# A change to a kernel

A Trainium2 kernel in raw Bass. Each change is traced through the code before it is run; then its result is given, and at the end why.

## The inputs

From the reference program:

~~~python
kernel_name = 'mk_conv_seq_d2_conv_nchw1024_r2_0e93b4'
~~~

The reference program's inputs, by name, type and shape:

~~~text
x: float32 [16, 512, 32, 32]
L0_conv_w1: float32 [32, 64, 144]
L0_conv_b1: float32 [2048]
L0_conv_w2: float32 [32, 16, 64]
L0_conv_b2: float32 [512]
L1_conv_theta_w: float32 [128, 512]
L1_conv_theta_b: float32 [128]
L1_conv_phi_w: float32 [128, 512]
L1_conv_phi_b: float32 [128]
L1_conv_g_w: float32 [128, 512]
L1_conv_g_b: float32 [128]
L1_conv_w_w: float32 [512, 128]
L1_conv_w_b: float32 [512]
L1_conv_bn_gamma: float32 [512]
L1_conv_bn_beta: float32 [512]
L1_conv_bn_mean: float32 [512]
L1_conv_bn_var: float32 [512]
~~~

## The kernel

This version passes the check below. Parts that the changes do not touch are left out, as marked.

~~~python
import concourse.bass as bass
from concourse import mybir
from contextlib import ExitStack
F32 = mybir.dt.float32
F32R = mybir.dt.float32r
ALU = mybir.AluOpType
ACT = mybir.ActivationFunctionType
AX = mybir.AxisListType
P = 128
BATCH, CHANNELS, SIDE = 16, 512, 32
PIXELS = SIDE * SIDE
PITCH = SIDE + 2
PADDED = PITCH * PITCH
BLOCKS = CHANNELS // P
HALF = PIXELS // 2
HALF_ROWS = SIDE // 2
HIDDEN, MODEL_CH, WINDOW = 64, 16, 144
MODELS = 32
GROUPS = BLOCKS
PAIRS = 4
SLOTS = 2 * GROUPS
GROUP_CHUNKS = 9
SHIFTS = [(0, 0)] + [(r, c) for r in (-1, 0, 1) for c in (-1, 0, 1) if (r, c) != (0, 0)]
QBLOCKS = PIXELS // P
QUARTER = 2 * P
QUARTERS = PIXELS // QUARTER
BN_EPS = 1e-5
def conv_attention(nc, x, w1_rows, w2_t, proj_t, ww, per_channel, out):
    with ExitStack() as ctx:
        def sb(name, shape, dt=F32):
            return ctx.enter_context(nc.sbuf_tensor(name, shape, dt))
        def sem(name):
            return ctx.enter_context(nc.semaphore(name))
        xp = sb("xp", [P, BLOCKS, PADDED])
        xp_hi = sb("xp_hi", [P, BLOCKS, PADDED], F32R)
        xp_lo = sb("xp_lo", [P, BLOCKS, PADDED], F32R)
# ... lines 37 to 42 left out
        w_mid_hi = sb("w_mid_hi", [P, GROUPS, PAIRS, P], F32R)
        w_mid_lo = sb("w_mid_lo", [P, GROUPS, PAIRS, P], F32R)
        w2s = sb("w2s", [P, GROUPS * PAIRS, 2 * MODEL_CH])
        wp_hi = sb("wp_hi", [P, 3, BLOCKS, P], F32R)
        wp_lo = sb("wp_lo", [P, 3, BLOCKS, P], F32R)
        ww_hi = sb("ww_hi", [P, CHANNELS], F32R)
        ww_lo = sb("ww_lo", [P, CHANNELS], F32R)
# ... lines 50 to 53 left out
        probs = sb("probs", [P, 2, PIXELS])
# ... lines 55 to 58 left out
        ident = sb("ident", [P, P])
# ... lines 60 to 64 left out
        bn_a = sb("bn_a", [P, BLOCKS])
        bn_b = sb("bn_b", [P, BLOCKS])
        neg_max = sb("neg_max", [P, 2])
        row_sum = sb("row_sum", [P, 2])
        row_inv = sb("row_inv", [P, 2])
        hidden_halves = hidden[:, :, :].rearrange("p q n -> p (q n)").rearrange("p (s n) -> p s n", s=2)
        stage = [probs[:, 0, :], probs[:, 1, :], hidden_halves[:, 0, :], hidden_halves[:, 0, :]]
        g_t = hidden_halves[:, 1, :]
        mid_raw = x1[:, 0:2, :].rearrange("p k n -> p (k n)").rearrange("p (g q m) -> p g q m", g=GROUPS, q=PAIRS)
        wp_raw = x1[:, 2:4, :].rearrange("p k n -> p (k n)")[:, 0:3 * BLOCKS * P].rearrange(
            "p (w k o) -> p w k o", w=3, k=BLOCKS)
        ww_raw = x1[:, 3, PIXELS - BLOCKS * P:PIXELS].rearrange("p (k o) -> p k o", k=BLOCKS)
        ps = ctx.enter_context(nc.psum_tensor("ps", [P, 8, HALF], F32))
        BANK_T, BANK_Y, BANK_Z = 4, 6, 7
        score_banks = [ps[:, 0:2, :], ps[:, 2:4, :]]
        def padded(t, k):
            return t[:, k, :].rearrange("p (h w) -> p h w", w=PITCH)
        def shifted(t, chunk, half):
            dr, dc = SHIFTS[chunk // BLOCKS]
            r0 = 1 + dr + HALF_ROWS * half
            return padded(t, chunk % BLOCKS)[:, r0:r0 + HALF_ROWS, 1 + dc:1 + dc + SIDE]
        def inside(t, k):
            return padded(t, k)[:, 1:1 + SIDE, 1:1 + SIDE]
        w_mid_loaded = sem("w_mid_loaded")
        w_l0_loaded = sem("w_l0_loaded")
        w_l1_loaded = sem("w_l1_loaded")
        borders_zero = sem("borders_zero")
        weights_zero = sem("weights_zero")
        ident_zero = sem("ident_zero")
        ident_ready = sem("ident_ready")
        w_mid_rounded = sem("w_mid_rounded")
        w_mid_split = sem("w_mid_split")
        wp_rounded = sem("wp_rounded")
# ... lines 98 to 102 left out
        ww_transposed = sem("ww_transposed")
        ww_rounded = sem("ww_rounded")
        ww_split = sem("ww_split")
        x_loaded = [sem("x_loaded_0"), sem("x_loaded_1"), sem("x_loaded_23")]
        xp_copied = sem("xp_copied")
        xp_rounded = sem("xp_rounded")
        xp_split = sem("xp_split")
        hidden_summed = sem("hidden_summed")
        hidden_ready = sem("hidden_ready")
        dx_summed = sem("dx_summed")
# ... lines 113 to 116 left out
        proj_biased = sem("proj_biased")
        tp_split = sem("tp_split")
        scored = sem("scored")
        max_found = sem("max_found")
        exp_done = sem("exp_done")
# ... lines 122 to 130 left out
        out_added = sem("out_added")
        stored = [sem("stored_0"), sem("stored_1")]
        TH, PH, G = 0, 1, 2
        T_PER = 2 * (QBLOCKS + 1)
        block = ctx.enter_context(nc.Block())
        @block.sync
        def _(sp):
            def load_x(n, k):
                sp.dma_start(stage[k], x[n, k * P:(k + 1) * P, :]).then_inc(x_loaded[min(k, 2)], 16)
            def load_first_blocks(n):
                sp.wait_ge(transposed, (n - 1) * T_PER)
                load_x(n, 0)
                load_x(n, 1)
# ... lines 144 to 147 left out
            def batch(n, has_next, has_second):
                if has_next:
                    sp.wait_ge(dx_summed, n * SLOTS + SLOTS)
                    load_x(n + 1, 2)
                    sp.wait_ge(xp_copied, (n + 1) * BLOCKS + 3)
                    load_x(n + 1, 3)
                for j in range(QUARTERS):
                    store_quarter(n, j)
                if has_second:
                    load_first_blocks(n + 2)
            load_x(0, 0)
            load_x(0, 1)
            load_x(0, 2)
            rows = w1_rows.rearrange("(g r) d -> r g d", g=GROUPS)
            sp.wait_ge(weights_zero, 1)
            for q in range(PAIRS):
                at, cut = 2 * P * q, 32 * q + 16
                sp.dma_start(mid_raw[0:cut, :, q, 0:HIDDEN], rows[at + P:at + P + cut]).then_inc(w_mid_loaded, 16)
                sp.dma_start(mid_raw[cut:P, :, q, HIDDEN:P], rows[at + P + cut:at + 2 * P]).then_inc(w_mid_loaded, 16)
            sp.wait_ge(xp_copied, 3)
            load_x(0, 3)
            for q in range(PAIRS):
                at = 2 * P * q
                sp.dma_start(w_first[32 * q:P, :, q, :], rows[at + 32 * q:at + P]).then_inc(w_l0_loaded, 16)
                sp.dma_start(w_last[0:32 * q + 32, :, q, :],
                             rows[at + 2 * P:at + 2 * P + 32 * q + 32]).then_inc(w_l0_loaded, 16)
# ... lines 174 to 189 left out
        W_MID_DMAS, W_L0_DMAS, W_L1_DMAS = 2 * PAIRS, 2 * PAIRS + 3, 4
        @block.tensor
        def _(pe):
            mm = nc.tensor.matmul
            def hidden_mid(n, s, q):
                half, grp = divmod(s, GROUPS)
                chunk = GROUP_CHUNKS * grp + 2 * q + 1
                if s > 0:
                    pe.wait_ge(hidden_ready, (n * SLOTS + s - 1) * PAIRS + q + 1)
                if s == 0 and q == 0:
                    pe.wait_ge(xp_split, n * BLOCKS + BLOCKS)
                mid_hi, mid_lo = w_mid_hi[:, grp, q, :], w_mid_lo[:, grp, q, :]
                for i, (w, image) in enumerate(((mid_hi, xp_hi), (mid_hi, xp_lo), (mid_lo, xp_hi))):
                    mm(ps[:, q, :], w, shifted(image, chunk, half), start=(i == 0), stop=False, skip_group_check=True)
            def hidden_ends(n, s, q):
                half, grp = divmod(s, GROUPS)
                chunk = GROUP_CHUNKS * grp + 2 * q
                mm(ps[0:HIDDEN, q, :], w_first[:, grp, q, :], shifted(xp, chunk, half), start=False, stop=True,
                   skip_group_check=True)
                mm(ps[HIDDEN:P, q, :], w_last[:, grp, q, :], shifted(xp, chunk + 2, half), start=False, stop=True,
                   skip_group_check=True).then_inc(hidden_summed, 1)
            def dx(n, s):
                pe.wait_ge(hidden_ready, n * SLOTS * PAIRS + (s + 1) * PAIRS)
                if s > 0:
                    pe.wait_ge(x1_ready, n * SLOTS + s)
                elif not (isinstance(n, int) and n == 0):
                    pe.wait_ge(out_added, n * 8)
                for q in range(PAIRS):
                    last = mm(ps[32 * q:32 * q + 32, BANK_Z, :], w2s[:, (s % GROUPS) * PAIRS + q, :],
                              hidden[:, q, :], start=True, stop=True)
                last.then_inc(dx_summed, 1)
            def project(n, half, w):
                bank = ps[:, BANK_T + (half * 3 + w) % 2, :]
                if w == TH:
                    pe.wait_ge(x1_split, n * SLOTS + GROUPS * (half + 1))
                step = half * 3 + w
                if step == 2 or step == 3:
                    pe.wait_ge(tp_split, n * 4 + step - 1)
                elif step == 4:
                    pe.wait_ge(proj_biased, n * 6 + 3)
                elif step == 5:
                    pe.wait_ge(tp_split, n * 4 + 3)
                cols = slice(half * HALF, (half + 1) * HALF)
                for k in range(BLOCKS):
                    mm(bank, wp_hi[:, w, k, :], x1_hi[:, k, cols], start=(k == 0), stop=False)
                    mm(bank, wp_hi[:, w, k, :], x1_lo[:, k, cols], start=False, stop=False)
                    last = mm(bank, wp_lo[:, w, k, :], x1_hi[:, k, cols], start=False, stop=(k == BLOCKS - 1))
                last.then_inc(projected, 1)
            def scores(n, i):
                if i == 0:
                    pe.wait_ge(tp_split, n * 4 + 4)
                if i >= 2:
                    pe.wait_ge(exp_done, n * QBLOCKS + i - 1)
                rows = slice(i * P, (i + 1) * P)
                for half in range(2):
                    bank, cols = ps[:, 2 * (i % 2) + half, :], slice(half * HALF, (half + 1) * HALF)
                    mm(bank, tp_hi[:, TH, rows], tp_hi[:, PH, cols], start=True, stop=False)
                    mm(bank, tp_hi[:, TH, rows], tp_lo[:, PH, cols], start=False, stop=False)
                    last = mm(bank, tp_lo[:, TH, rows], tp_hi[:, PH, cols], start=False, stop=True)
                last.then_inc(scored, 1)
            def transpose(n, tau):
                for u in range(2):
                    if tau == 0:
                        pe.wait_ge(proj_biased, n * 6 + 6)
                        src = g_t
                        if u == 0:
                            pe.wait_ge(tp_split, n * 4 + 4)
                    else:
                        if u == 0:
                            pe.wait_ge(normalized, n * QBLOCKS + tau)
                        pe.wait_ge(t_split, n * T_PER + 2 * (tau - 1) + u + 1)
                        src = probs[:, (tau - 1) % 2, :]
                    for v in range(4):
                        c = (4 * u + v) * P
                        last = nc.tensor.transpose(ps[:, BANK_T + u, v * P:(v + 1) * P], src[:, c:c + P], ident[:, :])
                    last.then_inc(transposed, 1)
# ... lines 266 to 276 left out
            def output(n, j, v):
                if v == 0:
                    pe.wait_ge(y_split, n * QUARTERS + j + 1)
                if j > 0 or v > 0:
                    pe.wait_ge(out_added, n * 8 + 2 * j + v)
                for e in range(2):
                    c = slice((2 * v + e) * P, (2 * v + e + 1) * P)
                    bank = ps[:, BANK_Z, e * QUARTER:(e + 1) * QUARTER]
                    mm(bank, ww_hi[:, c], y_hi[:, :], start=True, stop=False)
                    mm(bank, ww_hi[:, c], y_lo[:, :], start=False, stop=False)
                    last = mm(bank, ww_lo[:, c], y_hi[:, :], start=False, stop=True)
                last.then_inc(z_summed, 1)
            def image_slots(n, first_slot):
                for s in range(first_slot, SLOTS):
                    for q in range(PAIRS):
                        hidden_mid(n, s, q)
                    hidden_ends(n, s, 0)
                    dx(n, s - 1)
                    for q in range(1, PAIRS):
                        hidden_ends(n, s, q)
            def batch(n, has_next):
                project(n, 0, TH)
                dx(n, SLOTS - 1)
                project(n, 0, PH)
                project(n, 0, G)
                project(n, 1, TH)
                project(n, 1, PH)
                scores(n, 0)
                project(n, 1, G)
                scores(n, 1)
# ... lines 307 to 336 left out
                output(n, QUARTERS - 1, 0)
                output(n, QUARTERS - 1, 1)
                if has_next:
                    image_slots(n + 1, 1)
            pe.wait_ge(ident_ready, 1)
            pe.wait_ge(w_mid_split, 1)
            pe.wait_ge(w_l0_loaded, 16 * W_L0_DMAS)
            for q in range(PAIRS):
                hidden_mid(0, 0, q)
            for q in range(PAIRS):
                hidden_ends(0, 0, q)
            pe.wait_ge(ww_scaled, BLOCKS)
            for k in range(BLOCKS):
                last = nc.tensor.transpose(ps[:, BANK_T, k * P:(k + 1) * P], ww_raw[:, k, :], ident[:, :])
            last.then_inc(ww_transposed, 1)
            image_slots(0, 1)
            pe.wait_ge(wp_split, 1)
            pe.wait_ge(ww_split, 1)
            with pe.Fori(0, BATCH - 1) as n:
                batch(n, True)
            batch(BATCH - 1, False)
        @block.scalar
        def _(act):
            activation = nc.scalar.activation
            def relu(n, s, q):
                act.wait_ge(hidden_summed, n * SLOTS * PAIRS + s * PAIRS + q + 1)
                if q == 0 and s > 0:
                    act.wait_ge(dx_summed, n * SLOTS + s)
                grp = s % GROUPS
                activation(hidden[:, q, :], ps[:, q, :], ACT.Relu,
                           bias=b1s[:, grp * PAIRS + q:grp * PAIRS + q + 1]).then_inc(hidden_ready, 1)
            def round_x1(n, s):
                half, grp = divmod(s, GROUPS)
                act.wait_ge(x1_ready, n * SLOTS + s + 1)
                cols = slice(half * HALF, (half + 1) * HALF)
                nc.scalar.copy(x1_hi[:, grp, cols], x1[:, grp, cols]).then_inc(x1_rounded, 1)
            def bias_projection(n, half, w):
                step = half * 3 + w
                act.wait_ge(projected, n * 6 + step + 1)
                cols = slice(half * HALF, (half + 1) * HALF)
                if step == G:
                    act.wait_ge(dx_summed, n * SLOTS + SLOTS)
                dst = g_t[:, cols] if w == G else tp_hi[:, w, cols]
                activation(dst, ps[:, BANK_T + step % 2, :], ACT.Identity,
                           bias=pbs[:, w:w + 1]).then_inc(proj_biased, 1)
            def exp_rows(n, i):
                act.wait_ge(max_found, n * QBLOCKS + i + 1)
                if i < 2:
                    act.wait_ge(xp_copied, last_x_copied(n, i))
                else:
                    act.wait_ge(transposed, n * T_PER + 2 * i)
                activation(probs[:, i % 2, :], score_banks[i % 2], ACT.Exp, bias=neg_max[:, i % 2:i % 2 + 1],
                           accum_out=row_sum[:, i % 2:i % 2 + 1]).then_inc(exp_done, 1)
            def last_x_copied(n, i):
                return (n + 1) * BLOCKS + i + 1 if not (isinstance(n, int) and n == BATCH - 1) else BATCH * BLOCKS
            def round_transposed(n, tau):
                for u in range(2):
                    act.wait_ge(transposed, n * T_PER + 2 * tau + u + 1)
                    src = ps[:, BANK_T + u, :].rearrange("p (m n) -> p m n", m=4)
                    if tau == 0:
                        dst = g_hi[:, 4 * u:4 * u + 4, :]
                    else:
                        if u == 0 and tau >= 3 and tau % 2 == 1:
                            act.wait_ge(y_summed, n * QUARTERS + (tau - 1) // 2)
                        c = (tau - 1) % 2 * P
                        dst = pt_hi[:, 4 * u:4 * u + 4, c:c + P]
                    nc.scalar.copy(dst, src).then_inc(t_rounded, 1)
            def round_y(n, j):
                act.wait_ge(y_summed, n * QUARTERS + j + 1)
                if j > 0:
                    act.wait_ge(z_summed, n * 8 + 2 * j)
                nc.scalar.copy(y_hi[:, :], ps[:, BANK_Y, 0:QUARTER]).then_inc(y_rounded, 1)
            def round_image(n, k):
                act.wait_ge(xp_copied, n * BLOCKS + k + 1)
                nc.scalar.copy(xp_hi[:, k, :], xp[:, k, :]).then_inc(xp_rounded, 1)
            def image_slots(n, first_slot):
                for s in range(first_slot, SLOTS):
                    relu(n, s, 0)
                    round_x1(n, s - 1)
                    for q in range(1, PAIRS):
                        relu(n, s, q)
            def batch(n, has_next):
                bias_projection(n, 0, TH)
                round_x1(n, SLOTS - 1)
                if has_next:
                    round_image(n + 1, 0)
                bias_projection(n, 0, PH)
                if has_next:
                    round_image(n + 1, 1)
                bias_projection(n, 0, G)
                bias_projection(n, 1, TH)
                bias_projection(n, 1, PH)
                if has_next:
                    round_image(n + 1, 2)
                bias_projection(n, 1, G)
                exp_rows(n, 0)
                exp_rows(n, 1)
                round_transposed(n, 0)
                for i in range(QBLOCKS):
                    j = i // 2
                    if i % 2 == 0 and j > 0:
                        round_y(n, j - 1)
                    round_transposed(n, i + 1)
                    if i + 2 < QBLOCKS:
                        exp_rows(n, i + 2)
                    if has_next and i == 0:
                        round_image(n + 1, 3)
                if has_next:
                    relu(n + 1, 0, 0)
                    relu(n + 1, 0, 1)
                round_y(n, QUARTERS - 1)
                if has_next:
                    relu(n + 1, 0, 2)
                    relu(n + 1, 0, 3)
                    image_slots(n + 1, 1)
            act.wait_ge(w_mid_loaded, 16 * W_MID_DMAS)
            nc.scalar.copy(w_mid_hi[:, :, :, :], mid_raw).then_inc(w_mid_rounded, 1)
            for k in range(BLOCKS):
                round_image(0, k)
            act.wait_ge(w_l1_loaded, 16 * W_L1_DMAS)
            nc.scalar.copy(wp_hi[:, :, :, :], wp_raw).then_inc(wp_rounded, 1)
            act.wait_ge(w_l0_loaded, 16 * W_L0_DMAS)
            for q in range(PAIRS):
                relu(0, 0, q)
            act.wait_ge(var_ready, 1)
            nc.scalar.sqrt(bn_b[:, :], bn_a[:, :]).then_inc(std_ready, 1)
            act.wait_ge(ww_transposed, 1)
            nc.scalar.copy(ww_hi[:, :], ps[:, BANK_T, :]).then_inc(ww_rounded, 1)
            image_slots(0, 1)
            nc.scalar.preload_act_table(ACT.Exp)
            with act.Fori(0, BATCH - 1) as n:
                batch(n, True)
            batch(BATCH - 1, False)
        @block.vector
        def _(dve):
            stt = nc.vector.scalar_tensor_tensor
            def sum_x1(n, s):
                half, grp = divmod(s, GROUPS)
                dve.wait_ge(dx_summed, n * SLOTS + s + 1)
                image = inside(xp, grp)[:, half * HALF_ROWS:(half + 1) * HALF_ROWS, :]
                stt(out=x1[:, grp, half * HALF:(half + 1) * HALF].rearrange("p (h w) -> p h w", w=SIDE),
                    in0=ps[:, BANK_Z, :].rearrange("p (h w) -> p h w", w=SIDE), scalar=b2s[:, grp:grp + 1],
                    in1=image, op0=ALU.add, op1=ALU.add).then_inc(x1_ready, 1)
            def split_x1(n, s):
                half, grp = divmod(s, GROUPS)
                cols = slice(half * HALF, (half + 1) * HALF)
                dve.wait_ge(x1_rounded, n * SLOTS + s + 1)
                nc.vector.tensor_tensor(x1_lo[:, grp, cols], x1[:, grp, cols], x1_hi[:, grp, cols].bitcast(F32),
                                        ALU.subtract).then_inc(x1_split, 1)
            def split_projection(n, half, w):
                step = half * 3 + w
                dve.wait_ge(proj_biased, n * 6 + step + 1)
                cols = slice(half * HALF, (half + 1) * HALF)
                stt(out=tp_lo[:, w, cols], in0=ps[:, BANK_T + step % 2, :], scalar=pbs[:, w:w + 1],
                    in1=tp_hi[:, w, cols].bitcast(F32), op0=ALU.add, op1=ALU.subtract).then_inc(tp_split, 1)
            def copy_image(n, k):
                dve.wait_ge(x_loaded[min(k, 2)], (n + 1) * 16 if k < 2 else (n * 2 + k - 1) * 16)
                nc.vector.tensor_copy(inside(xp, k), stage[k].rearrange("p (h w) -> p h w", w=SIDE)
                                      ).then_inc(xp_copied, 1)
            def find_max(n, i):
                dve.wait_ge(scored, n * QBLOCKS + i + 1)
                nc.vector.tensor_reduce(neg_max[:, i % 2:i % 2 + 1], score_banks[i % 2], op=ALU.max, axis=AX.XY,
                                        negate=True).then_inc(max_found, 1)
            def invert_sum(n, i):
                e = slice(i % 2, i % 2 + 1)
                dve.wait_ge(exp_done, n * QBLOCKS + i + 1)
                nc.vector.reciprocal(row_inv[:, e], row_sum[:, e]).then_inc(inv_done, 1)
            def split_transposed(n, tau):
                for u in range(2):
                    dve.wait_ge(t_rounded, n * T_PER + 2 * tau + u + 1)
                    src = ps[:, BANK_T + u, :].rearrange("p (m n) -> p m n", m=4)
                    if tau == 0:
                        hi, lo = (t[:, 4 * u:4 * u + 4, :] for t in (g_hi, g_lo))
                    else:
                        c = (tau - 1) % 2 * P
                        hi, lo = (t[:, 4 * u:4 * u + 4, c:c + P] for t in (pt_hi, pt_lo))
                    nc.vector.tensor_tensor(lo, src, hi.bitcast(F32), ALU.subtract).then_inc(t_split, 1)
# ... lines 514 to 517 left out
            def add_out(n, j, v):
                dve.wait_ge(z_summed, n * 8 + 2 * j + v + 1)
                for e in range(2):
                    k = 2 * v + e
                    place = x1[:, k, j * QUARTER:(j + 1) * QUARTER]
                    last = stt(out=place, in0=ps[:, BANK_Z, e * QUARTER:(e + 1) * QUARTER],
                               scalar=shift[:, k:k + 1], in1=place, op0=ALU.add, op1=ALU.add)
                last.then_inc(out_added, 1)
            def batch(n, has_next):
# ... lines 527 to 532 left out
                split_projection(n, 0, PH)
                if has_next:
                    copy_image(n + 1, 1)
                split_projection(n, 1, TH)
                split_projection(n, 1, PH)
                if has_next:
                    copy_image(n + 1, 2)
                find_max(n, 0)
                find_max(n, 1)
                invert_sum(n, 0)
                split_transposed(n, 0)
                for i in range(QBLOCKS):
                    j = i // 2
# ... lines 546 to 553 left out
                    split_transposed(n, i + 1)
                    if i % 2 == 1 and j > 0:
                        add_out(n, j - 1, 1)
                    if has_next and i == 0:
                        copy_image(n + 1, 3)
                split_y(n, QUARTERS - 1)
                add_out(n, QUARTERS - 1, 0)
                add_out(n, QUARTERS - 1, 1)
# ... lines 562 to 567 left out
                    for s in range(GROUPS, SLOTS - 1):
                        sum_x1(n + 1, s)
                        split_x1(n + 1, s)
            nc.vector.memset(mid_raw, 0.0)
            nc.vector.memset(w_first[:, :, :, :], 0.0)
            nc.vector.memset(w_last[:, :, :, :], 0.0)
            nc.vector.memset(w2s[:, :, :], 0.0).then_inc(weights_zero, 1)
            dve.wait_ge(borders_zero, 1)
            copy_image(0, 0)
            copy_image(0, 1)
            dve.wait_ge(w_mid_rounded, 1)
            nc.vector.tensor_tensor(w_mid_lo[:, :, :, :], mid_raw, w_mid_hi[:, :, :, :].bitcast(F32),
                                    ALU.subtract).then_inc(w_mid_split, 1)
            copy_image(0, 2)
            copy_image(0, 3)
            dve.wait_ge(wp_rounded, 1)
            nc.vector.tensor_tensor(wp_lo[:, :, :, :], wp_raw, wp_hi[:, :, :, :].bitcast(F32),
                                    ALU.subtract).then_inc(wp_split, 1)
            steps = [0]
            def chain(instruction):
                steps[0] += 1
                instruction.then_inc(bn_step, 1)
                dve.wait_ge(bn_step, steps[0])
            WB, GAMMA, BETA, MEAN, VAR = range(5)
# ... lines 592 to 604 left out
            chain(tt(shift[:, :], shift[:, :], bn[:, BETA, :], ALU.add))
            for k in range(BLOCKS):
                ts(ww_raw[:, k, :], ww_raw[:, k, :], inv[:, k:k + 1], None, ALU.mult).then_inc(ww_scaled, 1)
            dve.wait_ge(ww_rounded, 1)
            tt(ww_lo[:, :], ps[:, BANK_T, :], ww_hi[:, :].bitcast(F32), ALU.subtract).then_inc(ww_split, 1)
            for s in range(SLOTS - 1):
                sum_x1(0, s)
                split_x1(0, s)
            with dve.Fori(0, BATCH - 1) as n:
# ... lines 614 to 616 left out
        def _(pool):
            def normalize(n, i):
                pool.wait_ge(inv_done, n * QBLOCKS + i + 1)
                rows = probs[:, i % 2, :]
                nc.gpsimd.tensor_tensor(rows, rows, row_inv[:, i % 2:i % 2 + 1].to_broadcast([P, PIXELS]),
                                        ALU.mult).then_inc(normalized, 1)
            def split_image(n, k):
                pool.wait_ge(xp_rounded, n * BLOCKS + k + 1)
                nc.gpsimd.tensor_tensor(xp_lo[:, k, :], xp[:, k, :], xp_hi[:, k, :].bitcast(F32),
                                        ALU.subtract).then_inc(xp_split, 1)
            def batch(n, has_next):
                if has_next:
                    for k in range(3):
                        split_image(n + 1, k)
                for i in range(QBLOCKS):
                    normalize(n, i)
                    if has_next and i == 1:
                        split_image(n + 1, 3)
            nc.gpsimd.memset(xp[:, :, :], 0.0).then_inc(borders_zero, 1)
            nc.gpsimd.memset(ident[:, :], 0.0).then_inc(ident_zero, 1)
            pool.wait_ge(ident_zero, 1)
            nc.gpsimd.affine_select(out=ident[:, :], in_=ident[:, :], compare_op=ALU.not_equal, fill=1.0, base=0,
                                    pattern=[[-1, P]], channel_multiplier=1).then_inc(ident_ready, 1)
            for k in range(BLOCKS):
                split_image(0, k)
            with pool.Fori(0, BATCH - 1) as n:
                batch(n, True)
            batch(BATCH - 1, False)
def kernel(x, L0_conv_w1, L0_conv_b1, L0_conv_w2, L0_conv_b2, L1_conv_theta_w, L1_conv_theta_b, L1_conv_phi_w,
# ... lines 646 to 663 left out
    aps = {name: nc.dram_tensor(f"in_{name}", a.shape, mybir.dt.from_np(a.dtype), kind="ExternalInput").ap()
           for name, a in arrays.items()}
    out = nc.dram_tensor("out", (BATCH, CHANNELS, PIXELS), F32, kind="ExternalOutput").ap()
# ... lines 667 to 670 left out
~~~

## The check

Each version is built for the chip and then run in the instruction-level simulator with its race detector on. The run must end, and the outputs must be finite and agree with the reference within bounds. A version can fail by a data race, a semaphore race, a deadlock, NaN or inf, wrong values, a read of memory that it has not written, or a refusal by the build. The simulator fills memory that was never written with NaN and refuses most reads of bytes that still belong to an earlier tile.

## Change 1, to the kernel above

~~~diff
--- before.py
+++ after.py
@@ -24,6 +24,9 @@
 QBLOCKS = PIXELS // P
 QUARTER = 2 * P
 QUARTERS = PIXELS // QUARTER
+ROWS_HELD = 4
+ARRIVAL = (1, 3, 0, 2)
+BY_VECTOR = 2
 BN_EPS = 1e-5
 def conv_attention(nc, x, w1_rows, w2_t, proj_t, ww, per_channel, out):
     with ExitStack() as ctx:
@@ -65,11 +68,14 @@
         bn_a = sb("bn_a", [P, BLOCKS])
         bn_b = sb("bn_b", [P, BLOCKS])
         neg_max = sb("neg_max", [P, 2])
-        row_sum = sb("row_sum", [P, 2])
-        row_inv = sb("row_inv", [P, 2])
+        row_sum = sb("row_sum", [P, ROWS_HELD])
+        row_inv = sb("row_inv", [P, ROWS_HELD])
         hidden_halves = hidden[:, :, :].rearrange("p q n -> p (q n)").rearrange("p (s n) -> p s n", s=2)
-        stage = [probs[:, 0, :], probs[:, 1, :], hidden_halves[:, 0, :], hidden_halves[:, 0, :]]
+        softmax_rows = [probs[:, 0, :], probs[:, 1, :], hidden_halves[:, 0, :], hidden_halves[:, 1, :]]
         g_t = hidden_halves[:, 1, :]
+        def stage(n, a):
+            whole = isinstance(n, int) and n == 0
+            return softmax_rows[a if whole else min(a, 2)]
         mid_raw = x1[:, 0:2, :].rearrange("p k n -> p (k n)").rearrange("p (g q m) -> p g q m", g=GROUPS, q=PAIRS)
         wp_raw = x1[:, 2:4, :].rearrange("p k n -> p (k n)")[:, 0:3 * BLOCKS * P].rearrange(
             "p (w k o) -> p w k o", w=3, k=BLOCKS)
@@ -89,6 +95,7 @@
         w_l0_loaded = sem("w_l0_loaded")
         w_l1_loaded = sem("w_l1_loaded")
         borders_zero = sem("borders_zero")
+        w_mid_zero = sem("w_mid_zero")
         weights_zero = sem("weights_zero")
         ident_zero = sem("ident_zero")
         ident_ready = sem("ident_ready")
@@ -106,7 +113,8 @@
         x_loaded = [sem("x_loaded_0"), sem("x_loaded_1"), sem("x_loaded_23")]
         xp_copied = sem("xp_copied")
         xp_rounded = sem("xp_rounded")
-        xp_split = sem("xp_split")
+        xp_split_odd = sem("xp_split_odd")
+        xp_split_even = sem("xp_split_even")
         hidden_summed = sem("hidden_summed")
         hidden_ready = sem("hidden_ready")
         dx_summed = sem("dx_summed")
@@ -131,12 +139,15 @@
         out_added = sem("out_added")
         stored = [sem("stored_0"), sem("stored_1")]
         TH, PH, G = 0, 1, 2
+        PROJECTIONS = [(0, TH), (0, PH), (0, G), (1, PH), (1, TH), (1, G)]
+        TP_ORDER = [p for p in PROJECTIONS if p[1] != G]
         T_PER = 2 * (QBLOCKS + 1)
         block = ctx.enter_context(nc.Block())
         @block.sync
         def _(sp):
-            def load_x(n, k):
-                sp.dma_start(stage[k], x[n, k * P:(k + 1) * P, :]).then_inc(x_loaded[min(k, 2)], 16)
+            def load_x(n, a):
+                k = ARRIVAL[a]
+                sp.dma_start(stage(n, a), x[n, k * P:(k + 1) * P, :]).then_inc(x_loaded[min(a, 2)], 16)
             def load_first_blocks(n):
                 sp.wait_ge(transposed, (n - 1) * T_PER)
                 load_x(n, 0)
@@ -157,15 +168,15 @@
                     load_first_blocks(n + 2)
             load_x(0, 0)
             load_x(0, 1)
-            load_x(0, 2)
             rows = w1_rows.rearrange("(g r) d -> r g d", g=GROUPS)
-            sp.wait_ge(weights_zero, 1)
+            sp.wait_ge(w_mid_zero, 1)
             for q in range(PAIRS):
                 at, cut = 2 * P * q, 32 * q + 16
                 sp.dma_start(mid_raw[0:cut, :, q, 0:HIDDEN], rows[at + P:at + P + cut]).then_inc(w_mid_loaded, 16)
                 sp.dma_start(mid_raw[cut:P, :, q, HIDDEN:P], rows[at + P + cut:at + 2 * P]).then_inc(w_mid_loaded, 16)
-            sp.wait_ge(xp_copied, 3)
+            load_x(0, 2)
             load_x(0, 3)
+            sp.wait_ge(weights_zero, 1)
             for q in range(PAIRS):
                 at = 2 * P * q
                 sp.dma_start(w_first[32 * q:P, :, q, :], rows[at + 32 * q:at + P]).then_inc(w_l0_loaded, 16)
@@ -196,14 +207,16 @@
                 chunk = GROUP_CHUNKS * grp + 2 * q + 1
                 if s > 0:
                     pe.wait_ge(hidden_ready, (n * SLOTS + s - 1) * PAIRS + q + 1)
-                if s == 0 and q == 0:
-                    pe.wait_ge(xp_split, n * BLOCKS + BLOCKS)
+                elif q < 2:
+                    pe.wait_ge(xp_split_odd, n * BY_VECTOR + q + 1)
                 mid_hi, mid_lo = w_mid_hi[:, grp, q, :], w_mid_lo[:, grp, q, :]
                 for i, (w, image) in enumerate(((mid_hi, xp_hi), (mid_hi, xp_lo), (mid_lo, xp_hi))):
                     mm(ps[:, q, :], w, shifted(image, chunk, half), start=(i == 0), stop=False, skip_group_check=True)
             def hidden_ends(n, s, q):
                 half, grp = divmod(s, GROUPS)
                 chunk = GROUP_CHUNKS * grp + 2 * q
+                if s == 0 and q == 0:
+                    pe.wait_ge(xp_split_even, (n + 1) * (BLOCKS - BY_VECTOR))
                 mm(ps[0:HIDDEN, q, :], w_first[:, grp, q, :], shifted(xp, chunk, half), start=False, stop=True,
                    skip_group_check=True)
                 mm(ps[HIDDEN:P, q, :], w_last[:, grp, q, :], shifted(xp, chunk + 2, half), start=False, stop=True,
@@ -219,16 +232,15 @@
                               hidden[:, q, :], start=True, stop=True)
                 last.then_inc(dx_summed, 1)
             def project(n, half, w):
-                bank = ps[:, BANK_T + (half * 3 + w) % 2, :]
-                if w == TH:
+                step = PROJECTIONS.index((half, w))
+                bank = ps[:, BANK_T + step % 2, :]
+                if step in (0, 3):
                     pe.wait_ge(x1_split, n * SLOTS + GROUPS * (half + 1))
-                step = half * 3 + w
-                if step == 2 or step == 3:
-                    pe.wait_ge(tp_split, n * 4 + step - 1)
-                elif step == 4:
-                    pe.wait_ge(proj_biased, n * 6 + 3)
-                elif step == 5:
-                    pe.wait_ge(tp_split, n * 4 + 3)
+                if step >= 2:
+                    if PROJECTIONS[step - 2][1] == G:
+                        pe.wait_ge(proj_biased, n * 6 + step - 1)
+                    else:
+                        pe.wait_ge(tp_split, n * 4 + TP_ORDER.index(PROJECTIONS[step - 2]) + 1)
                 cols = slice(half * HALF, (half + 1) * HALF)
                 for k in range(BLOCKS):
                     mm(bank, wp_hi[:, w, k, :], x1_hi[:, k, cols], start=(k == 0), stop=False)
@@ -237,7 +249,7 @@
                 last.then_inc(projected, 1)
             def scores(n, i):
                 if i == 0:
-                    pe.wait_ge(tp_split, n * 4 + 4)
+                    pe.wait_ge(tp_split, n * 4 + 3)
                 if i >= 2:
                     pe.wait_ge(exp_done, n * QBLOCKS + i - 1)
                 rows = slice(i * P, (i + 1) * P)
@@ -250,15 +262,16 @@
             def transpose(n, tau):
                 for u in range(2):
                     if tau == 0:
-                        pe.wait_ge(proj_biased, n * 6 + 6)
                         src = g_t
                         if u == 0:
                             pe.wait_ge(tp_split, n * 4 + 4)
+                        else:
+                            pe.wait_ge(proj_biased, n * 6 + 6)
                     else:
                         if u == 0:
                             pe.wait_ge(normalized, n * QBLOCKS + tau)
                         pe.wait_ge(t_split, n * T_PER + 2 * (tau - 1) + u + 1)
-                        src = probs[:, (tau - 1) % 2, :]
+                        src = softmax_rows[(tau - 1) % ROWS_HELD]
                     for v in range(4):
                         c = (4 * u + v) * P
                         last = nc.tensor.transpose(ps[:, BANK_T + u, v * P:(v + 1) * P], src[:, c:c + P], ident[:, :])
@@ -286,21 +299,20 @@
                     mm(bank, ww_hi[:, c], y_lo[:, :], start=False, stop=False)
                     last = mm(bank, ww_lo[:, c], y_hi[:, :], start=False, stop=True)
                 last.then_inc(z_summed, 1)
-            def image_slots(n, first_slot):
-                for s in range(first_slot, SLOTS):
-                    for q in range(PAIRS):
-                        hidden_mid(n, s, q)
-                    hidden_ends(n, s, 0)
-                    dx(n, s - 1)
-                    for q in range(1, PAIRS):
-                        hidden_ends(n, s, q)
+            def image_slot(n, s):
+                for q in range(PAIRS):
+                    hidden_mid(n, s, q)
+                hidden_ends(n, s, 0)
+                dx(n, s - 1)
+                for q in range(1, PAIRS):
+                    hidden_ends(n, s, q)
             def batch(n, has_next):
                 project(n, 0, TH)
                 dx(n, SLOTS - 1)
                 project(n, 0, PH)
                 project(n, 0, G)
+                project(n, 1, PH)
                 project(n, 1, TH)
-                project(n, 1, PH)
                 scores(n, 0)
                 project(n, 1, G)
                 scores(n, 1)
@@ -337,19 +349,24 @@
                 output(n, QUARTERS - 1, 0)
                 output(n, QUARTERS - 1, 1)
                 if has_next:
-                    image_slots(n + 1, 1)
-            pe.wait_ge(ident_ready, 1)
-            pe.wait_ge(w_mid_split, 1)
+                    for s in range(1, SLOTS):
+                        image_slot(n + 1, s)
             pe.wait_ge(w_l0_loaded, 16 * W_L0_DMAS)
             for q in range(PAIRS):
+                pe.wait_ge(w_mid_split, 1)
                 hidden_mid(0, 0, q)
             for q in range(PAIRS):
                 hidden_ends(0, 0, q)
+            for s in range(1, GROUPS):
+                pe.wait_ge(w_mid_split, s + 1)
+                image_slot(0, s)
+            pe.wait_ge(ident_ready, 1)
             pe.wait_ge(ww_scaled, BLOCKS)
             for k in range(BLOCKS):
-                last = nc.tensor.transpose(ps[:, BANK_T, k * P:(k + 1) * P], ww_raw[:, k, :], ident[:, :])
+                last = nc.tensor.transpose(ps[:, BANK_Y, k * P:(k + 1) * P], ww_raw[:, k, :], ident[:, :])
             last.then_inc(ww_transposed, 1)
-            image_slots(0, 1)
+            for s in range(GROUPS, SLOTS):
+                image_slot(0, s)
             pe.wait_ge(wp_split, 1)
             pe.wait_ge(ww_split, 1)
             with pe.Fori(0, BATCH - 1) as n:
@@ -371,7 +388,7 @@
                 cols = slice(half * HALF, (half + 1) * HALF)
                 nc.scalar.copy(x1_hi[:, grp, cols], x1[:, grp, cols]).then_inc(x1_rounded, 1)
             def bias_projection(n, half, w):
-                step = half * 3 + w
+                step = PROJECTIONS.index((half, w))
                 act.wait_ge(projected, n * 6 + step + 1)
                 cols = slice(half * HALF, (half + 1) * HALF)
                 if step == G:
@@ -381,14 +398,17 @@
                            bias=pbs[:, w:w + 1]).then_inc(proj_biased, 1)
             def exp_rows(n, i):
                 act.wait_ge(max_found, n * QBLOCKS + i + 1)
-                if i < 2:
+                if i < 3:
                     act.wait_ge(xp_copied, last_x_copied(n, i))
                 else:
-                    act.wait_ge(transposed, n * T_PER + 2 * i)
-                activation(probs[:, i % 2, :], score_banks[i % 2], ACT.Exp, bias=neg_max[:, i % 2:i % 2 + 1],
-                           accum_out=row_sum[:, i % 2:i % 2 + 1]).then_inc(exp_done, 1)
+                    act.wait_ge(transposed, n * T_PER + 2 * (i - ROWS_HELD) + 4)
+                e = slice(i % ROWS_HELD, i % ROWS_HELD + 1)
+                activation(softmax_rows[i % ROWS_HELD], score_banks[i % 2], ACT.Exp,
+                           bias=neg_max[:, i % 2:i % 2 + 1], accum_out=row_sum[:, e]).then_inc(exp_done, 1)
             def last_x_copied(n, i):
-                return (n + 1) * BLOCKS + i + 1 if not (isinstance(n, int) and n == BATCH - 1) else BATCH * BLOCKS
+                if isinstance(n, int) and n == BATCH - 1:
+                    return BATCH * BLOCKS
+                return (n + 1) * BLOCKS + (i + 1 if i < 2 else BLOCKS)
             def round_transposed(n, tau):
                 for u in range(2):
                     act.wait_ge(transposed, n * T_PER + 2 * tau + u + 1)
@@ -406,41 +426,45 @@
                 if j > 0:
                     act.wait_ge(z_summed, n * 8 + 2 * j)
                 nc.scalar.copy(y_hi[:, :], ps[:, BANK_Y, 0:QUARTER]).then_inc(y_rounded, 1)
-            def round_image(n, k):
-                act.wait_ge(xp_copied, n * BLOCKS + k + 1)
-                nc.scalar.copy(xp_hi[:, k, :], xp[:, k, :]).then_inc(xp_rounded, 1)
-            def image_slots(n, first_slot):
-                for s in range(first_slot, SLOTS):
-                    relu(n, s, 0)
-                    round_x1(n, s - 1)
-                    for q in range(1, PAIRS):
-                        relu(n, s, q)
+            def round_image(n, a):
+                act.wait_ge(xp_copied, n * BLOCKS + a + 1)
+                nc.scalar.copy(xp_hi[:, ARRIVAL[a], :], xp[:, ARRIVAL[a], :]).then_inc(xp_rounded, 1)
+            def image_slot(n, s):
+                relu(n, s, 0)
+                round_x1(n, s - 1)
+                for q in range(1, PAIRS):
+                    relu(n, s, q)
             def batch(n, has_next):
                 bias_projection(n, 0, TH)
                 round_x1(n, SLOTS - 1)
+                bias_projection(n, 0, PH)
                 if has_next:
                     round_image(n + 1, 0)
-                bias_projection(n, 0, PH)
+                bias_projection(n, 0, G)
                 if has_next:
                     round_image(n + 1, 1)
-                bias_projection(n, 0, G)
+                bias_projection(n, 1, PH)
+                if has_next:
+                    round_image(n + 1, 2)
                 bias_projection(n, 1, TH)
-                bias_projection(n, 1, PH)
-                if has_next:
-                    round_image(n + 1, 2)
+                if has_next:
+                    round_image(n + 1, 3)
+                exp_rows(n, 0)
                 bias_projection(n, 1, G)
-                exp_rows(n, 0)
                 exp_rows(n, 1)
                 round_transposed(n, 0)
                 for i in range(QBLOCKS):
                     j = i // 2
-                    if i % 2 == 0 and j > 0:
-                        round_y(n, j - 1)
-                    round_transposed(n, i + 1)
-                    if i + 2 < QBLOCKS:
-                        exp_rows(n, i + 2)
-                    if has_next and i == 0:
-                        round_image(n + 1, 3)
+                    if i % 2 == 0:
+                        if i + 2 < QBLOCKS:
+                            exp_rows(n, i + 2)
+                        if j > 0:
+                            round_y(n, j - 1)
+                        round_transposed(n, i + 1)
+                    else:
+                        round_transposed(n, i + 1)
+                        if i + 2 < QBLOCKS:
+                            exp_rows(n, i + 2)
                 if has_next:
                     relu(n + 1, 0, 0)
                     relu(n + 1, 0, 1)
@@ -448,22 +472,28 @@
                 if has_next:
                     relu(n + 1, 0, 2)
                     relu(n + 1, 0, 3)
-                    image_slots(n + 1, 1)
+                    for s in range(1, SLOTS):
+                        image_slot(n + 1, s)
+            round_image(0, 0)
             act.wait_ge(w_mid_loaded, 16 * W_MID_DMAS)
-            nc.scalar.copy(w_mid_hi[:, :, :, :], mid_raw).then_inc(w_mid_rounded, 1)
-            for k in range(BLOCKS):
-                round_image(0, k)
-            act.wait_ge(w_l1_loaded, 16 * W_L1_DMAS)
-            nc.scalar.copy(wp_hi[:, :, :, :], wp_raw).then_inc(wp_rounded, 1)
+            for grp in range(GROUPS):
+                nc.scalar.copy(w_mid_hi[:, grp, :, :], mid_raw[:, grp, :, :]).then_inc(w_mid_rounded, 1)
+                if grp < BLOCKS - 1:
+                    round_image(0, grp + 1)
             act.wait_ge(w_l0_loaded, 16 * W_L0_DMAS)
             for q in range(PAIRS):
                 relu(0, 0, q)
+            act.wait_ge(w_l1_loaded, 16 * W_L1_DMAS)
+            nc.scalar.copy(wp_hi[:, :, :, :], wp_raw).then_inc(wp_rounded, 1)
             act.wait_ge(var_ready, 1)
             nc.scalar.sqrt(bn_b[:, :], bn_a[:, :]).then_inc(std_ready, 1)
+            nc.scalar.preload_act_table(ACT.Exp)
+            for s in range(1, GROUPS):
+                image_slot(0, s)
             act.wait_ge(ww_transposed, 1)
-            nc.scalar.copy(ww_hi[:, :], ps[:, BANK_T, :]).then_inc(ww_rounded, 1)
-            image_slots(0, 1)
-            nc.scalar.preload_act_table(ACT.Exp)
+            nc.scalar.copy(ww_hi[:, :], ps[:, BANK_Y, :]).then_inc(ww_rounded, 1)
+            for s in range(GROUPS, SLOTS):
+                image_slot(0, s)
             with act.Fori(0, BATCH - 1) as n:
                 batch(n, True)
             batch(BATCH - 1, False)
@@ -484,21 +514,26 @@
                 nc.vector.tensor_tensor(x1_lo[:, grp, cols], x1[:, grp, cols], x1_hi[:, grp, cols].bitcast(F32),
                                         ALU.subtract).then_inc(x1_split, 1)
             def split_projection(n, half, w):
-                step = half * 3 + w
+                step = PROJECTIONS.index((half, w))
                 dve.wait_ge(proj_biased, n * 6 + step + 1)
                 cols = slice(half * HALF, (half + 1) * HALF)
                 stt(out=tp_lo[:, w, cols], in0=ps[:, BANK_T + step % 2, :], scalar=pbs[:, w:w + 1],
                     in1=tp_hi[:, w, cols].bitcast(F32), op0=ALU.add, op1=ALU.subtract).then_inc(tp_split, 1)
-            def copy_image(n, k):
-                dve.wait_ge(x_loaded[min(k, 2)], (n + 1) * 16 if k < 2 else (n * 2 + k - 1) * 16)
-                nc.vector.tensor_copy(inside(xp, k), stage[k].rearrange("p (h w) -> p h w", w=SIDE)
+            def copy_image(n, a):
+                dve.wait_ge(x_loaded[min(a, 2)], (n + 1) * 16 if a < 2 else (n * 2 + a - 1) * 16)
+                nc.vector.tensor_copy(inside(xp, ARRIVAL[a]), stage(n, a).rearrange("p (h w) -> p h w", w=SIDE)
                                       ).then_inc(xp_copied, 1)
+            def split_image(n, a):
+                k = ARRIVAL[a]
+                dve.wait_ge(xp_rounded, n * BLOCKS + a + 1)
+                nc.vector.tensor_tensor(xp_lo[:, k, :], xp[:, k, :], xp_hi[:, k, :].bitcast(F32),
+                                        ALU.subtract).then_inc(xp_split_odd, 1)
             def find_max(n, i):
                 dve.wait_ge(scored, n * QBLOCKS + i + 1)
                 nc.vector.tensor_reduce(neg_max[:, i % 2:i % 2 + 1], score_banks[i % 2], op=ALU.max, axis=AX.XY,
                                         negate=True).then_inc(max_found, 1)
             def invert_sum(n, i):
-                e = slice(i % 2, i % 2 + 1)
+                e = slice(i % ROWS_HELD, i % ROWS_HELD + 1)
                 dve.wait_ge(exp_done, n * QBLOCKS + i + 1)
                 nc.vector.reciprocal(row_inv[:, e], row_sum[:, e]).then_inc(inv_done, 1)
             def split_transposed(n, tau):
@@ -533,13 +568,16 @@
                 split_projection(n, 0, PH)
                 if has_next:
                     copy_image(n + 1, 1)
+                    split_image(n + 1, 0)
+                    copy_image(n + 1, 2)
+                split_projection(n, 1, PH)
+                if has_next:
+                    split_image(n + 1, 1)
+                    copy_image(n + 1, 3)
                 split_projection(n, 1, TH)
-                split_projection(n, 1, PH)
-                if has_next:
-                    copy_image(n + 1, 2)
                 find_max(n, 0)
+                invert_sum(n, 0)
                 find_max(n, 1)
-                invert_sum(n, 0)
                 split_transposed(n, 0)
                 for i in range(QBLOCKS):
                     j = i // 2
@@ -554,8 +592,6 @@
                     split_transposed(n, i + 1)
                     if i % 2 == 1 and j > 0:
                         add_out(n, j - 1, 1)
-                    if has_next and i == 0:
-                        copy_image(n + 1, 3)
                 split_y(n, QUARTERS - 1)
                 add_out(n, QUARTERS - 1, 0)
                 add_out(n, QUARTERS - 1, 1)
@@ -568,18 +604,24 @@
                     for s in range(GROUPS, SLOTS - 1):
                         sum_x1(n + 1, s)
                         split_x1(n + 1, s)
-            nc.vector.memset(mid_raw, 0.0)
+            nc.vector.memset(mid_raw, 0.0).then_inc(w_mid_zero, 1)
             nc.vector.memset(w_first[:, :, :, :], 0.0)
             nc.vector.memset(w_last[:, :, :, :], 0.0)
             nc.vector.memset(w2s[:, :, :], 0.0).then_inc(weights_zero, 1)
             dve.wait_ge(borders_zero, 1)
             copy_image(0, 0)
             copy_image(0, 1)
-            dve.wait_ge(w_mid_rounded, 1)
-            nc.vector.tensor_tensor(w_mid_lo[:, :, :, :], mid_raw, w_mid_hi[:, :, :, :].bitcast(F32),
-                                    ALU.subtract).then_inc(w_mid_split, 1)
+            split_image(0, 0)
+            def split_w_mid(grp):
+                dve.wait_ge(w_mid_rounded, grp + 1)
+                nc.vector.tensor_tensor(w_mid_lo[:, grp, :, :], mid_raw[:, grp, :, :],
+                                        w_mid_hi[:, grp, :, :].bitcast(F32), ALU.subtract).then_inc(w_mid_split, 1)
+            split_w_mid(0)
+            split_image(0, 1)
             copy_image(0, 2)
             copy_image(0, 3)
+            for grp in range(1, GROUPS):
+                split_w_mid(grp)
             dve.wait_ge(wp_rounded, 1)
             nc.vector.tensor_tensor(wp_lo[:, :, :, :], wp_raw, wp_hi[:, :, :, :].bitcast(F32),
                                     ALU.subtract).then_inc(wp_split, 1)
@@ -605,9 +647,12 @@
             chain(tt(shift[:, :], shift[:, :], bn[:, BETA, :], ALU.add))
             for k in range(BLOCKS):
                 ts(ww_raw[:, k, :], ww_raw[:, k, :], inv[:, k:k + 1], None, ALU.mult).then_inc(ww_scaled, 1)
+            for s in range(GROUPS - 1):
+                sum_x1(0, s)
+                split_x1(0, s)
             dve.wait_ge(ww_rounded, 1)
-            tt(ww_lo[:, :], ps[:, BANK_T, :], ww_hi[:, :].bitcast(F32), ALU.subtract).then_inc(ww_split, 1)
-            for s in range(SLOTS - 1):
+            tt(ww_lo[:, :], ps[:, BANK_Y, :], ww_hi[:, :].bitcast(F32), ALU.subtract).then_inc(ww_split, 1)
+            for s in range(GROUPS - 1, SLOTS - 1):
                 sum_x1(0, s)
                 split_x1(0, s)
             with dve.Fori(0, BATCH - 1) as n:
@@ -617,28 +662,30 @@
         def _(pool):
             def normalize(n, i):
                 pool.wait_ge(inv_done, n * QBLOCKS + i + 1)
-                rows = probs[:, i % 2, :]
-                nc.gpsimd.tensor_tensor(rows, rows, row_inv[:, i % 2:i % 2 + 1].to_broadcast([P, PIXELS]),
+                rows, e = softmax_rows[i % ROWS_HELD], slice(i % ROWS_HELD, i % ROWS_HELD + 1)
+                nc.gpsimd.tensor_tensor(rows, rows, row_inv[:, e].to_broadcast([P, PIXELS]),
                                         ALU.mult).then_inc(normalized, 1)
-            def split_image(n, k):
-                pool.wait_ge(xp_rounded, n * BLOCKS + k + 1)
+            def split_image(n, a):
+                k = ARRIVAL[a]
+                pool.wait_ge(xp_rounded, n * BLOCKS + a + 1)
                 nc.gpsimd.tensor_tensor(xp_lo[:, k, :], xp[:, k, :], xp_hi[:, k, :].bitcast(F32),
-                                        ALU.subtract).then_inc(xp_split, 1)
+                                        ALU.subtract).then_inc(xp_split_even, 1)
             def batch(n, has_next):
                 if has_next:
-                    for k in range(3):
-                        split_image(n + 1, k)
-                for i in range(QBLOCKS):
+                    split_image(n + 1, 2)
+                normalize(n, 0)
+                normalize(n, 1)
+                if has_next:
+                    split_image(n + 1, 3)
+                for i in range(2, QBLOCKS):
                     normalize(n, i)
-                    if has_next and i == 1:
-                        split_image(n + 1, 3)
             nc.gpsimd.memset(xp[:, :, :], 0.0).then_inc(borders_zero, 1)
             nc.gpsimd.memset(ident[:, :], 0.0).then_inc(ident_zero, 1)
             pool.wait_ge(ident_zero, 1)
             nc.gpsimd.affine_select(out=ident[:, :], in_=ident[:, :], compare_op=ALU.not_equal, fill=1.0, base=0,
                                     pattern=[[-1, P]], channel_multiplier=1).then_inc(ident_ready, 1)
-            for k in range(BLOCKS):
-                split_image(0, k)
+            split_image(0, 2)
+            split_image(0, 3)
             with pool.Fori(0, BATCH - 1) as n:
                 batch(n, True)
             batch(BATCH - 1, False)
~~~

### Trace

**1. The hunks, in the diff's order.**
- Constants: `ROWS_HELD = 4`, `ARRIVAL = (1, 3, 0, 2)`, `BY_VECTOR = 2`.
- `row_sum` and `row_inv` grow to 4 columns. `softmax_rows` has four entries: both `probs` rows and both halves of `hidden`. `stage(n, a)` gives four places for image 0 and three afterwards.
- Semaphores `w_mid_zero`, `xp_split_odd` and `xp_split_even`. `PROJECTIONS` and `TP_ORDER` swap steps 3 and 4.
- Sync: `load_x` goes by arrival. `load_x(0, 2)` moves to after the mid-weight loads, and the wait on `xp_copied` before `load_x(0, 3)` is removed.
- Tensor: new waits in `hidden_mid`, `hidden_ends`, `project`, `scores` and `transpose`. The prologue is split by group, and the ww transpose goes to `BANK_Y`.
- Scalar: projection order, `exp_rows` with four rows, rounding order, prologue.
- Vector: `split_image` for arrivals 0 and 1, `split_w_mid` by group, `copy_image` positions, early `sum_x1`.
- Pool: arrivals 2 and 3 only, `normalize` over four rows.

**2. Block order against the chunks.** `hidden_mid(n, 0, q)` uses chunks 1, 3, 5, 7, whose `chunk % BLOCKS` is 1, 3, 1, 3. These are `ARRIVAL[0]` and `ARRIVAL[1]`. The waits at q=0 and q=1 are `xp_split_odd` ≥ 2n+1 and 2n+2, and DVE makes two increments per image. `hidden_ends(n, 0, 0)` reads chunks 0 and 2 after `xp_split_even` ≥ 2(n+1). Slot 1 begins at chunk 9 and its mids are chunks 10, 12, 14, 16, in even blocks, and that wait comes earlier on the same queue. Each read has its producer.

**3. Can the four-row softmax overwrite a live row?** `exp_rows(n, 2)` writes `hidden` half 0 after `xp_copied` reaches (n+1)·4+4, so both staged blocks have left it. ACT has also passed `dx_summed` ≥ 8n+8 at step 2. `exp_rows(n, 3)` writes the `g_t` half after `transposed` ≥ 18n − 2 + 4 = 18n+2, which is both halves of tau 0. i=4 reuses row 0 after 18n+4 (tau 1), and i=7 reuses row 3 after 18n+10 (tau 4). `relu(n + 1, 0, 0)` follows `round_transposed(n, 8)`, whose wait covers all 18 transposes. `row_sum` and `row_inv` use the same i % 4. The rows hold.

**4. Projection steps.** The order is (0,TH), (0,PH), (0,G), (1,PH), (1,TH), (1,G). Steps 2 and 3 wait for `tp_split` 1 and 2, step 4 for `proj_biased` 3, step 5 for `tp_split` 3. The banks alternate 4, 5. `scores(n, 0)` needs TH half 0 and PH in both halves, which are the first three entries of `TP_ORDER`, so 4n+3 is enough. `transpose(n, 0)` with u=0 reads `g_t` columns 0 to 511, covered by step 4's wait for `proj_biased` 3, and bank 4 is free at `tp_split` 4. With u=1 it waits for `proj_biased` 6, which covers both the columns and bank 5. TH half 1 is ready before `scores(n, 4)` provided the omitted part of `batch` still puts it after `transpose(n, 0)`; that order is not printed.

**5. Does a cycle of waits appear in the prologue?** DVE runs copy 0, copy 1, `split_image(0, 0)` (needs rounded 1), `split_w_mid(0)`, `split_image(0, 1)`, copy 2, copy 3, `split_w_mid(1..3)`. ACT runs round 0, w_mid 0, round 1, w_mid 1, round 2, w_mid 2, round 3, w_mid 3. Round 2 needs only copy 2, and DVE reaches it after round 1. Pool needs rounded 3 and 4. PE then sums slot 0 and ACT does its relus, then wp, which releases DVE's `wp_rounded` wait. BN and `ww_scaled` follow. `sum_x1(0, 0..2)` needs `dx_summed` 1 to 3, and PE reaches dx 2 in `image_slot(0, 3)` before its transpose wait. After it, ww rounding needs only PE. No cycle is seen.

**6. The aliasing with x1 in that prologue.** `sum_x1(0, 0..2)` writes columns 0 to 511 of blocks 0, 1 and 2. `mid_raw` (blocks 0 and 1) was last read by `split_w_mid(3)`, and `wp_raw` (block 2, and block 3 up to 511) by the wp split, both earlier on DVE with `chain`'s waits on `bn_step` between; ACT's reads came before those by semaphore. `ww_raw` is block 3 from 512, untouched by these sums. `BANK_Y` holds the transpose until `ww_split`, which PE waits for before the loop.

**7. Image 0 loads.** The Sync queue now has:
`load_x(0, 2)`
`load_x(0, 3)`
`sp.wait_ge(weights_zero, 1)`.
Their destinations are `softmax_rows[2]` and `softmax_rows[3]`, which are disjoint, so the destinations do not clash. Which semaphore do they raise? `.then_inc(x_loaded[min(a, 2)], 16)` gives `x_loaded[2]` for a=2 and a=3 alike. DVE's `copy_image(0, 2)` waits for `(n * 2 + a - 1) * 16` = 16, and `copy_image(0, 3)` for 32.

With both DMAs in flight, is 16 proof that load 2 landed? The Trainium skill's DMA page says that a DMA raises its semaphore through up to 16 engines finishing independently, that completion is not FIFO per issuing engine, and that two DMAs in flight on one semaphore can satisfy the earlier wait with the later one's increments. For example, 10 increments from load 2 and 6 from load 3 meet the wait at 16 while six engines' parts of block 0 are missing. Before the change, `sp.wait_ge(xp_copied, 3)` stood ahead of `load_x(0, 3)` and held it back until copy 2 was done. No other wait lies between the two issues now. DVE's earlier waits concern copies 0 and 1 and the mid weights; none holds back Sync's second issue. The suspicion stands.

**8. The same semaphore in the loop.** `load_x(n + 1, 2)` is followed by `sp.wait_ge(xp_copied, (n + 1) * BLOCKS + 3)` and only then `load_x(n + 1, 3)`. For n=0 the waits are 48 and 64, with one DMA in flight each time. The fault is confined to image 0. The weight loads share semaphores too, but `w_mid_loaded` is awaited at its full total of 128.

**9. Pool and Vector splits.** Both write `xp_lo` in different blocks. Their sources `xp` and `xp_hi` are ordered by `xp_rounded`, and each has its own counter, so neither `xp_split` semaphore has mixed producers.

**10. Weighing.** Unseen lines in `batch` on PE and DVE could hide more, but the printed lines already give a fault in the prologue: the wait for 16 on `x_loaded[2]` can be met by increments of two unordered DMAs. The same flaw also makes the read of `stage(0, 2)` unordered with its write, but its root is the shared semaphore, so a semaphore race is forecast ahead of a data race.

Verdict before the run: it fails with a semaphore race (chance of passing: 6 in 100).

### Result

The version failed with a semaphore race.

~~~text
SemaphoreRace: DVE (I-2240) waits for semaphore $121 x_loaded_23 >= 16, which can be met by SP (I-63) (incremented it to 16) and also by SP (I-64) (incremented it to 32): on hardware the wait may pass after either.
~~~

## Trying a fix

Step 7 found this fault: DVE I-2240 is `copy_image(0, 2)`, waiting for `x_loaded_23` at 16, while SP I-63 and I-64 are `load_x(0, 2)` and `load_x(0, 3)`. A counter per arrival keeps both loads in flight. The removed `xp_copied` wait likely also held back image 1's first loads in left-out lines; a wait for 2 supplies that.

~~~diff
--- before.py
+++ after.py
@@ -111,5 +111,5 @@
         ww_rounded = sem("ww_rounded")
         ww_split = sem("ww_split")
-        x_loaded = [sem("x_loaded_0"), sem("x_loaded_1"), sem("x_loaded_23")]
+        x_loaded = [sem("x_loaded_0"), sem("x_loaded_1"), sem("x_loaded_2"), sem("x_loaded_3")]
         xp_copied = sem("xp_copied")
         xp_rounded = sem("xp_rounded")
@@ -148,5 +148,5 @@
             def load_x(n, a):
                 k = ARRIVAL[a]
-                sp.dma_start(stage(n, a), x[n, k * P:(k + 1) * P, :]).then_inc(x_loaded[min(a, 2)], 16)
+                sp.dma_start(stage(n, a), x[n, k * P:(k + 1) * P, :]).then_inc(x_loaded[a], 16)
             def load_first_blocks(n):
                 sp.wait_ge(transposed, (n - 1) * T_PER)
@@ -178,4 +178,5 @@
             load_x(0, 3)
             sp.wait_ge(weights_zero, 1)
+            sp.wait_ge(xp_copied, 2)
             for q in range(PAIRS):
                 at = 2 * P * q
@@ -521,5 +522,5 @@
                     in1=tp_hi[:, w, cols].bitcast(F32), op0=ALU.add, op1=ALU.subtract).then_inc(tp_split, 1)
             def copy_image(n, a):
-                dve.wait_ge(x_loaded[min(a, 2)], (n + 1) * 16 if a < 2 else (n * 2 + a - 1) * 16)
+                dve.wait_ge(x_loaded[a], (n + 1) * 16)
                 nc.vector.tensor_copy(inside(xp, ARRIVAL[a]), stage(n, a).rearrange("p (h w) -> p h w", w=SIDE)
                                       ).then_inc(xp_copied, 1)
~~~

Each arrival raises its own counter once per image, so (n+1)·16 names one DMA, and the next load on that counter follows the previous copy. The wait for two copies orders later Sync loads after the reads of `probs`. It cannot close a cycle: both copies need only loads already issued, `borders_zero` and earlier DVE work. One more semaphore is taken. The left-out loop lines and the new projection order remain the main risk. Chance of passing: 77 in 100.

The patched version passed the check.

The pass confirms that one counter per arrival removes the race with both loads still in flight; it was not run on a chip. `sp.wait_ge(xp_copied, 2)` adds order that no run tested alone. Its reason was a guess at left-out lines, and no printed line needs it. It gives up an overlap: Sync issues the `w_first` and `w_last` loads only after copies 0 and 1. No other printed place needs mending.

## Why change 1 failed

For a wait on a count, an increment it did not count is safe if ordered after the wait, or after the increments that it counted. The second load's increments were ordered after neither. In the passing kernel `sp.wait_ge(xp_copied, 3)` issued that load only after the first was copied. The Trainium skill's DMA page reports stale reads on trn2 from a shared counter; a chip could copy a partly landed block, which was not run.

The trace in hindsight. Step 7 decided it: it found the shared counter, the removed wait and the threshold 16. Its example recounts: 10 + 6 = 16, with six of sixteen engine parts of the first load missing. Step 8 recounts too: 48 and 64 for n=0, and 8 weight DMAs give 128. The pass of the patched version closes, for the simulator, the doubts of steps 4 and 10 about the left-out parts of `batch`, which the patch left alone. It does not show whether the added wait for two copies was needed. The unordered read of `stage(0, 2)` named in step 10 has the same cause, and separate counters end it as well.

To carry over. When a change gives two DMA loads separate buffers and drops the wait between their issues, check whether they still raise one semaphore and whether a reader waits for less than the sum of both.
